# A change to a kernel

A Trainium2 kernel in raw Bass. Each change is traced through the code before it is run; then its result is given, and at the end why.

## The inputs

The reference program's inputs, by name, type and shape:

~~~text
x: float32 [6250, 256]
src: int32 [100000]
dst: int32 [100000]
L0_gnn_W: float32 [8, 256, 32]
L0_gnn_a_src: float32 [8, 32, 1]
L0_gnn_a_dst: float32 [8, 32, 1]
L0_ffn_gate_w: float32 [256, 16]
L0_ffn_gate_b: float32 [16]
L0_ffn_w1: float32 [16, 256, 512]
L0_ffn_b1: float32 [16, 512]
L0_ffn_w2: float32 [16, 512, 256]
L0_ffn_b2: float32 [16, 256]
L0_ffn_gamma: float32 [256]
L0_ffn_beta: float32 [256]
~~~

## The kernel

This version passes the check below. Parts that the changes do not touch are left out, as marked.

~~~python
from contextlib import ExitStack
import concourse.bass as bass
from concourse import mybir
from concourse.alu_op_type import AluOpType as ALU
ACT = mybir.ActivationFunctionType
AXIS_FREE = mybir.AxisListType.X
F32 = mybir.dt.float32
I32 = mybir.dt.int32
U32 = mybir.dt.uint32
BF16 = mybir.dt.bfloat16
P = 128
NODES = 6250
EDGES = 100000
HEADS, F_IN, F_OUT = 8, 256, 32
EXPERTS, HIDDEN, TOP_K = 16, 512, 2
# ... lines 16 to 20 left out
TILES = -(-NODES // P)
LAST_ROWS = NODES - (TILES - 1) * P
CHUNKS = -(-EDGES // P)
# ... lines 24 to 27 left out
ROW = F_IN + HEADS
PARTS = 4
AD = PARTS * HEADS
FAR = 2.0 ** 100
# ... lines 32 to 38 stand in the diff
assert TILES % BATCH == 0 and SLOT_TILES <= P and ROW <= 512
def build_program(nc, x, src, dst, w_gnn, a_src, a_dst, gate_w, gate_b, w1, b1, w2, b2, gamma, beta, out):
    ctx = ExitStack()
    with ctx:
        ctx.enter_context(nc.allow_non_contiguous_dma(reason="one dst per chunk, few and small"))
        def sb(name, shape, dt=F32):
            return ctx.enter_context(nc.sbuf_tensor(name, shape, dt))
        def dram(name, shape, dt=F32):
            return nc.dram_tensor(name, shape, dt, kind="Internal").ap()
        def sem(name):
            return ctx.enter_context(nc.semaphore(name))
        node_rows = dram("node_rows", [TILES * P, ROW])
        y0_rows = dram("y0_rows", [TILES * P, F_IN])
        choice_rows = dram("choice_rows", [TILES * P * TOP_K, F_IN])
        src_pad = dram("src_pad", [CHUNKS * P], I32)
# ... lines 54 to 60 stand in the diff
        region3 = sb("region3", [P, 2 * STEPS + 24 * P])
        x_all = region0[:, 0:TILES * F_IN].rearrange("p (t f) -> p t f", f=F_IN)
        w2_sb = region1[:, :]
        acc = region1[:, 0:TILES * ROW]
        acc_t = acc.rearrange("p (t c) -> p t c", c=ROW)
        over_chunks = region1[:, 0:10 * CHUNKS].rearrange("p (n c) -> p n c", c=CHUNKS)
# ... lines 67 to 73 stand in the diff
            behind += width
            return region1[0:parts, behind - width:behind]
        rows_at = 3072 + 8 * ROW
        rows_i = region2[:, rows_at:rows_at + 2 * STEP_BLOCKS * P].rearrange("p (s m) -> p s m", m=P).bitcast(I32)
# ... lines 78 to 83 left out
        beside_x = TILES * F_IN
# ... lines 85 to 90 left out
        src_idx = region3[:, STEPS:2 * STEPS].bitcast(U32)
        oh_base = 2 * STEPS
        onehot = region3[:, oh_base:oh_base + 24 * P].rearrange("p (s m) -> p s m", m=P)
# ... lines 94 to 104 stand in the diff
        iota_col = sb("iota_col", [P, 1])
        ident = sb("ident", [P, P])
        before = sb("before", [P, P])
        ones = sb("ones", [P, P])
        kcol_i = sb("kcol_i", [P, STEP_BLOCKS], I32)
# ... lines 110 to 139 left out
        rsum = sb("rsum", [P, TILES, HEADS])
        rstd_y = sb("rstd_y", [P, TILES])
# ... lines 142 to 155 stand in the diff
        cnt_f = sb("cnt_f", [P, EXPERTS])
        cnt_i = sb("cnt_i", [P, EXPERTS], I32)
        ntile = sb("ntile", [P, EXPERTS])
        incl = sb("incl", [P, EXPERTS])
# ... lines 160 to 169 stand in the diff
        gamma_bc = sb("gamma_bc", [P, F_IN])
        beta_bc = sb("beta_bc", [P, F_IN])
        bank = [ctx.enter_context(nc.psum_tensor(f"bank{i}", [P, 512], F32)) for i in range(8)]
# ... lines 173 to 179 stand in the diff
        x_tail_zero = sem("x_tail_zero")
        ends_step, chunk_out, chunk_in = sem("ends_step"), sem("chunk_out"), sem("chunk_in")
# ... lines 182 to 200 left out
        scale_ok, s_ok = sem("scale_ok"), sem("s_ok")
        late_step, late_exp, late_mm = sem("late_step"), sem("late_exp"), sem("late_mm")
# ... lines 203 to 212 stand in the diff
        xg_tr, xgt_ok = sem("xg_tr"), sem("xgt_ok")
# ... lines 214 to 217 left out
        e_norm_ok, e_x1b_ok, e_gamma_ok = sem("e_norm_ok"), sem("e_x1b_ok"), sem("e_gamma_ok")
# ... lines 219 to 240 stand in the diff
        H_OUTS = (TILES - 1) // H_GROUP + 1
        def landed(i, ring):
            return 16 * (i // ring + 1)
        def x_landed(q):
            return 16 if q < BATCHES - 1 else 32
# ... lines 246 to 271 left out
        X_BANKS, HIDT_BANKS, Y_BANKS = (0, 1), (2, 3), (6, 7)
# ... lines 273 to 282 left out
        E_TILES = (3, 6, 7, 7, 7, 7, 7, 3, 2)
# ... lines 284 to 286 left out
        E_SLOTS = 4
# ... lines 288 to 314 left out
        def sync_program(d):
# ... lines 316 to 365 left out
            for q in range(BATCHES):
# ... lines 367 to 369 left out
                while w2_at < EXPERTS and ((w2_at + 1) * FC * F_IN <= done * ROW or done == TILES):
                    d.dma_start(w2_sb.rearrange("p (x c f) -> p x c f", c=FC, f=F_IN)[:, w2_at, :, :],
# ... lines 372 to 377 stand in the diff
                    experts = experts_of(d, j)
# ... lines 379 to 413 left out
        def scalar_program(s):
            def copy(out_, in_):
                return s.activation(out_, in_, ACT.Copy)
# ... lines 417 to 421 left out
            s.wait_ge(pool_consts, POOL_CONSTS["pad"])
# ... lines 423 to 425 left out
            s.dma_start(gate_b_bc[:, :], gate_b.partition_broadcast(P)).then_inc(gate_in, 16)
# ... lines 427 to 437 stand in the diff
            def copy_h(t):
                s.wait_ge(h_mm, t + 1)
                if t >= 8 and t % H_GROUP == 0:
                    g = t // H_GROUP - 2
                    s.wait_ge(h_out[g % 2], landed(g, 2))
# ... lines 443 to 503 left out
            def norm(q):
# ... lines 505 to 511 left out
                if q >= 2:
                    s.wait_ge(y_out[q % 2], landed(q - 2, 2))
                for t in range(t0, t0 + BATCH):
                    s.activation(y_all[:, q % 2, t % BATCH, :], x_all[:, t, :], ACT.Identity,
                                 bias=shift[:, t:t + 1], scale=rstd[:, t:t + 1]).then_inc(y0_ok)
# ... lines 517 to 527 stand in the diff
            s.wait_ge(slot_step, SLOT["expert_row"])
            experts = None
            for j in range(SLOT_TILES):
# ... lines 531 to 535 left out
                for f in range(FC):
                    ins = s.activation(hidt_buf[:, j % 2, f * P:(f + 1) * P],
# ... lines 538 to 540 left out
            def y0_again(i):
                t0, n, sl = e_first[i], E_TILES[i], i % E_SLOTS
# ... lines 543 to 554 left out
            for i in range(LAST_E + 1):
                t0, n, sl = e_first[i], E_TILES[i], i % E_SLOTS
                s.wait_ge(ln_shift, BATCHES + i + 1)
                for k in range(n):
                    t = t0 + k
                    s.activation(e_y[sl][:, k, :], e_y[sl][:, k, :], ACT.Identity, bias=shift_y[:, t:t + 1],
                                 scale=rstd_y[:, t:t + 1]).then_inc(e_norm_ok)
# ... lines 562 to 569 left out
        def gpsimd_program(p):
            p.memset(pad_i[:, 0:P], 0)
            p.memset(pad_i[:, P:2 * P], -1).then_inc(pool_consts)
            p.iota(iota_row_i[:, :], [[1, P]], base=0, channel_multiplier=0)
# ... lines 574 to 581 stand in the diff
                    p.tensor_tensor(w_by_a[:, n, c, :], w_cat[:, c, 0:F_IN], a_bc[:, n, :], ALU.mult).then_inc(w_by_a_ok)
# ... lines 583 to 597 left out
            for g in range(GROUPS):
# ... lines 599 to 607 left out
                for j in range(GROUP):
# ... lines 609 to 627 stand in the diff
                p.indirect_dma_start(xg_buf[:, j % XG, :], None, y0_rows,
                                     bass.IndirectOffsetOnAxis(token_u[:, j:j + 1], 0)).then_inc(xg_in[j % XG], 16)
            p.wait_ge(slot_step, SLOT["token"])
            for q in (BATCHES - 2, BATCHES - 1):
                p.wait_ge(y_out[q % 2], landed(q, 2))
# ... lines 633 to 652 left out
        def tensor_program(pe):
# ... lines 654 to 760 left out
            def norm(q):
                def gate_logits(t):
# ... lines 763 to 766 left out
                    for c in range(KC):
                        ins = pe.matmul(lg, yt_buf[:, t % 2, c * P:(c + 1) * P], gate_sb[:, c, :], start=(c == 0),
# ... lines 769 to 771 left out
                for t in range(t0, t0 + BATCH):
# ... lines 773 to 777 left out
                    for c in range(KC):
                        ins = pe.transpose(bank[4 + t % 2][:, c * P:(c + 1) * P],
                                           y_all[:, q % 2, t % BATCH, c * P:(c + 1) * P], ident[:, :])
                    ins.then_inc(y0_tr)
# ... lines 782 to 802 stand in the diff
                    pe.wait_ge(slot_step, SLOT["dest_u"])
                if j >= 2:
                    pe.wait_ge(xgt_ok, j - 1)
                for c in range(KC):
                    ins = pe.transpose(bank[X_BANKS[j % 2]][:, c * P:(c + 1) * P],
                                       xg_buf[:, j % XG, c * P:(c + 1) * P], ident[:, :])
                ins.then_inc(xg_tr)
            def layer1(j):
# ... lines 811 to 814 left out
                for f in range(FC):
                    for c in range(KC):
                        ins = pe.matmul(bank[HIDT_BANKS[j % 2]][:, f * P:(f + 1) * P],
# ... lines 818 to 855 left out
        def vector_program(v):
# ... lines 857 to 980 left out
            for t in range(TILES):
# ... lines 982 to 991 left out
                v.tensor_scalar(xn_buf[:, t % 4, :], x_all[:, t, :], mean_var[:, t, 0:1], rstd[:, t:t + 1],
                                ALU.subtract, ALU.mult).then_inc(xn_ok)
                if t == 1:
                    attention_columns()
            v.wait_ge(ln_rstd, BATCHES)
            v.tensor_scalar(rstd_plus[:, :], rstd[:, :], 1.0, None, ALU.add).then_inc(scale_ok)
# ... lines 998 to 1006 stand in the diff
            v.tensor_tensor(attn_rest[:, 0, :, :], attn_dst[:, :, :], attn_parts[:, :, 0, :],
                            ALU.subtract).then_inc(part_step)
# ... lines 1009 to 1099 left out
            v.tensor_reduce(late_min[:, :], late[:, :], AXIS_FREE, ALU.min).then_inc(late_step)
            v.wait_ge(late_step, LATE["late_min"])
            v.tensor_scalar(late_min[:, :], late_min[:, :], neg_max[:, GROUPS:GROUPS + 1], EXP_TOP, ALU.subtract,
                            ALU.min).then_inc(late_step)
            v.wait_ge(late_mm, 2)
# ... lines 1105 to 1111 stand in the diff
                sums = rsum[:, t0:t0 + BATCH, :]
                if q == 0:
                    v.wait_ge(late_step, LATE["eps"])
                    v.wait_ge(acc_add, STEPS)
# ... lines 1116 to 1132 stand in the diff
                inverse_std(BATCHES + q + 1, q * BATCH, BATCH, rstd)
                shifts(BATCHES + q + 1, q * BATCH, BATCH, rstd, shift)
# ... lines 1135 to 1183 stand in the diff
                                rank[:, :, :].unsqueeze(1).broadcast_to([P, TOP_K, BATCH, EXPERTS]),
                                ALU.mult).then_inc(choose_step)
# ... lines 1186 to 1247 stand in the diff
                    v.wait_ge(layer1_mm, j - 1)
# ... lines 1249 to 1338 left out
~~~

## The check

Each version is built for the chip and then run in the instruction-level simulator with its race detector on. The run must end, and the outputs must be finite and agree with the reference within bounds. A version can fail by a data race, a semaphore race, a deadlock, NaN or inf, wrong values, a read of memory that it has not written, or a refusal by the build. The simulator fills memory that was never written with NaN and refuses most reads of bytes that still belong to an earlier tile. The race detector takes semaphore waits and drains, with what follows from them, as order. Queue order serves between TensorE's matmuls and transposes, except in the row-tile case below; on another engine it does not order a compute instruction's write after an earlier compute instruction's read, whatever the distance. It also counts as data races, when nothing orders them, two engines on one PSUM bank and 32-partition quadrant, reads included; two matmuls from different row tiles of one tiling mode into one bank and quadrant; and two Pool instructions in which different Q7 cores both read or both write the same 16 partitions, the cores being counted from each operand's start partition. A wait on an engine's compute instruction covers its earlier compute instructions. Most reads of SBUF or PSUM bytes last written under another tensor's name are refused, padding included.

## Change 1, to the kernel above

~~~diff
--- before.py
+++ after.py
@@ -32,7 +32,7 @@
 BATCH = 7
 BATCHES = TILES // BATCH
 SLOT_TILES = (NODES * TOP_K + EXPERTS * (P - 1)) // P
-BLOCKS = EXPERTS * TILES
+PAIRS = -(-TILES // 2)
 NO_ROW = 1 << 20
 KC = F_IN // P
 FC = HIDDEN // P
@@ -54,7 +54,6 @@
         dst_pad = dram("dst_pad", [CHUNKS * P], I32)
         dloc_rows = dram("dloc_rows", [STEP_BLOCKS * P, P], BF16)
         chunk_rows = dram("chunk_rows", [2 * CHUNKS])
-        slot_table = dram("slot_table", [(BLOCKS + 1) * P, 1], I32)
         region0 = sb("region0", [P, TILES * F_IN + 2 * BATCH * F_IN])
         region1 = sb("region1", [P, EXPERTS * FC * F_IN])
         region2 = sb("region2", [P, 7 * 1024 + 512])
@@ -67,7 +66,6 @@
         first_bc, delta_bc, iota_chunk, junk = [over_chunks[:, n, :] for n in range(4)]
         row_a, row_b, row_c, row_d = [over_chunks[0:1, n, :] for n in range(4, 8)]
         ends_i = over_chunks[0:1, 8:10, :].bitcast(I32)
-        blank = region1[0:BLOCKS // BATCH, 10 * CHUNKS:10 * CHUNKS + BATCH * P].bitcast(I32)
         behind = TILES * ROW
         def next_behind(parts, width):
             nonlocal behind
@@ -94,11 +92,22 @@
         onehot_t = region1[:, TILES * ROW:TILES * ROW + 8 * P].bitcast(BF16).rearrange(
             "p (r s m) -> p r s m", r=2, m=P)
         b2_bc = region3[:, 0:EXPERTS * F_IN]
-        cut = [0, TILES * EXPERTS, TILES * 8, TILES * 8, (TILES + 1) * EXPERTS]
-        logits, top_v, top_i, base = [
-            region0[:, beside_x + sum(cut[:n + 1]):beside_x + sum(cut[:n + 2])].rearrange("p (t e) -> p t e", e=e)
-            for n, e in enumerate((EXPERTS, 8, 8, EXPERTS))]
-        top_i = top_i.bitcast(U32)
+        cut = [0, 2 * BATCH * EXPERTS, TILES * 8, BATCH * 8, (TILES + 1) * EXPERTS, PAIRS * P // 2]
+        logits, top_v, top_i, base, pair_tables = [
+            region0[:, beside_x + sum(cut[:n + 1]):beside_x + sum(cut[:n + 2])] for n in range(5)]
+        logits = logits.rearrange("p (s t e) -> p s t e", s=2, e=EXPERTS)
+        top_v = top_v.rearrange("p (t e) -> p t e", e=8)
+        top_i = top_i.rearrange("p (t e) -> p t e", e=8).bitcast(U32)
+        base = base.rearrange("p (t e) -> p t e", e=EXPERTS)
+        pair_tables = pair_tables.bitcast(BF16).rearrange("p (s m) -> p s m", m=P)
+        tables_at = 4608
+        slot_1h = region2[:, tables_at:tables_at + 2 * BATCH * TOP_K * P // 2].bitcast(BF16).rearrange(
+            "p (s t k m) -> p s t k m", s=2, t=BATCH, m=P)
+        tables_at += 2 * BATCH * TOP_K * P // 2
+        tile_1h = region2[:, tables_at:tables_at + 2 * BATCH * TOP_K * 32].bitcast(BF16).rearrange(
+            "p (s t k m) -> p s t k m", s=2, t=BATCH, m=64)
+        tables_at += 2 * BATCH * TOP_K * 32
+        pair_tile = region2[:, tables_at:tables_at + 6 * P // 2].bitcast(BF16).rearrange("p (s m) -> p s m", m=P)
         iota_row_i = sb("iota_row_i", [P, P], I32)
         iota_row = sb("iota_row", [P, P])
         iota_col_i = sb("iota_col_i", [P, 1], I32)
@@ -142,14 +151,38 @@
         shift_y = sb("shift_y", [P, TILES])
         gate_sb = sb("gate_sb", [P, KC, EXPERTS])
         gate_b_bc = sb("gate_b_bc", [P, EXPERTS])
-        top_f = sb("top_f", [P, BATCH, TOP_K])
+        top_f = sb("top_f", [P, TOP_K, BATCH])
+        pos_i = sb("pos_i", [P, TOP_K, BATCH], I32)
+        hi_i = sb("hi_i", [P, TOP_K, BATCH], I32)
+        lo_i = sb("lo_i", [P, TOP_K, BATCH], I32)
+        lo = sb("lo", [P, 2, TOP_K, BATCH])
+        key = sb("key", [P, TOP_K, BATCH])
+        first_i = sb("first_i", [P, BATCH, EXPERTS], I32)
+        keyrow = sb("keyrow", [P, BATCH, EXPERTS, 2])
+        expert64_i = sb("expert64_i", [P, EXPERTS, 2], I32)
+        expert64 = sb("expert64", [P, EXPERTS, 2])
+        number_i = sb("number_i", [P, TOP_K], I32)
+        number = sb("number", [P, TOP_K])
+        keep = sb("keep", [P, EXPERTS, BATCH])
+        running = sb("running", [P, EXPERTS, BATCH])
+        bad_row = sb("bad_row", [P, 1])
+        iota_b = sb("iota_b", [P, P], BF16)
+        bits_i = sb("bits_i", [P, 5], I32)
+        bits = sb("bits", [P, 5])
+        pair_mask = sb("pair_mask", [P, 2 * EXPERTS])
+        expert_mask = sb("expert_mask", [P, EXPERTS])
+        pair_junk = sb("pair_junk", [P, 4, 2 * EXPERTS])
+        pair_scale = sb("pair_scale", [P, PAIRS])
+        pair_first = sb("pair_first", [P, PAIRS])
+        pair_first_i = sb("pair_first_i", [P, PAIRS], I32)
+        pair_col = sb("pair_col", [P, PAIRS])
+        expert_first = sb("expert_first", [P, 1])
+        no_row = sb("no_row", [P, SLOT_TILES])
         chosen = sb("chosen", [P, TOP_K, BATCH, EXPERTS])
-        both = sb("both", [P, BATCH, EXPERTS])
+        both = sb("both", [P, EXPERTS, BATCH])
         rank = sb("rank", [P, BATCH, EXPERTS])
         picked = sb("picked", [P, TOP_K, BATCH, EXPERTS])
         pos_f = sb("pos_f", [P, TOP_K, BATCH])
-        pos_i = sb("pos_i", [P, TOP_K, TILES], U32)
-        dest_i = sb("dest_i", [P, TILES, TOP_K], I32)
         row_ok = sb("row_ok", [P, 1])
         weight = sb("weight", [P, TOP_K, TILES])
         gap = sb("gap", [P, TILES])
@@ -160,10 +193,7 @@
         excl = sb("excl", [P, EXPERTS])
         small = sb("small", [P, 6])
         smalls = sb("smalls", [P, EXPERTS])
-        blk_i = sb("blk_i", [P, 1], U32)
         expert_row = sb("expert_row", [1, P], I32)
-        slots_i = sb("slots_i", [P, P], I32)
-        slots_f = sb("slots_f", [P, P])
         dest_u = sb("dest_u", [P, P], U32)
         token_u = sb("token_u", [P, P], U32)
         b1_col = sb("b1_col", [P, FC, EXPERTS])
@@ -173,7 +203,6 @@
         dst_pad_in, src_pad_in, ends_in = sem("dst_pad_in"), sem("src_pad_in"), sem("ends_in")
         w_gnn_in, gate_in, b1_in = sem("w_gnn_in"), sem("gate_in"), sem("b1_in")
         x_in = [sem(f"x_in{q}") for q in range(BATCHES)]
-        table_blank = sem("table_blank")
         rows_in = [sem(f"rows_in{b}") for b in range(STEP_BLOCKS)]
         w2_in, b2_in = sem("w2_in"), sem("b2_in")
         pool_consts, consts = sem("pool_consts"), sem("consts")
@@ -203,10 +232,14 @@
         y_out = [sem(f"y_out{i}") for i in range(2)]
         residual_step, y0_ok, y0_tr, y0t_ok = sem("residual_step"), sem("y0_ok"), sem("y0_tr"), sem("y0t_ok")
         gate_mm, choose_step = sem("gate_mm"), sem("choose_step")
-        total_mm, before_mm = sem("total_mm"), sem("before_mm")
+        before_mm = sem("before_mm")
         weight_step, gap_exp = sem("weight_step"), sem("gap_exp")
-        table_out, slots_in = sem("table_out"), sem("slots_in")
-        slot_step, slot_tr = sem("slot_step"), sem("slot_tr")
+        x1_ok, tile_1h_ok, tile_number_ok = sem("x1_ok"), sem("tile_1h_ok"), sem("tile_number_ok")
+        slot_1h_ok = sem("slot_1h_ok")
+        table_mm, pair_tables_ok, pair_tile_ok, slots_mm = (
+            sem("table_mm"), sem("pair_tables_ok"), sem("pair_tile_ok"), sem("slots_mm"))
+        pair_first_ok = sem("pair_first_ok")
+        slot_step, slot_tr, c_const_step = sem("slot_step"), sem("slot_tr"), sem("c_const_step")
         xg_in = [sem(f"xg_in{i}") for i in range(8)]
         yb_out = [sem(f"yb_out{i}") for i in range(3)]
         w1_in = [sem(f"w1_in{i}") for i in range(4)]
@@ -219,22 +252,27 @@
         e_mm, e_out_act, e_out_dve = sem("e_mm"), sem("e_out_act"), sem("e_out_dve")
         def at(names):
             return {name: i + 1 for i, name in enumerate(names)}
-        POOL_CONSTS = at(["pad", "iotas", "blank", "dest"])
+        POOL_CONSTS = at(["pad", "iotas", "numbers"])
         CONSTS = at(["iota_f", "consts", "far_zero", "inits"])
         TABLE = at([("count", b) for b in range(STEP_BLOCKS)] + [("step_c", b) for b in range(STEP_BLOCKS)]
                    + ["step_ci"] + [("delta", b) for b in range(STEP_BLOCKS)]
                    + ["step_t", "step_tc", "tile_row", "tfirst"])
         PART = at(["hi", "rest0", "mid", "rest1", "lo"])
         LATE = at(["late", "late_plus", "late_min", "late_top", "eps_row", "eps", "base0"])
-        RESIDUAL = at(["sums", "rsum", "gat", "x1"])
+        RESIDUAL = at(["sums", "rsum", "gat"])
         WEIGHT = at(["gap", "gap1", "weight0", "weight1"])
-        SLOT = at([f"d{i}" for i in range(13)] + ["blk", "expert_row", "slots_f", "dest_u", "tok0", "token"])
+        SLOT = at(["cnt", "cnt_i", "ntile_i", "ntile", "incl", "excl", "expert", "expert_top", "first", "first_delta",
+                   "pairs_i", "pairs_tile", "pair_col", "expert_row", "no_row", "dest_u", "tok0", "token"])
+        C_CONST = at(["bits_i0", "bits_i1", "bits", "expert_pair", "masks", "tile256", "scale"])
         CHOOSE_ONE = ([("logits", 0)] + [("top", t) for t in range(BATCH)] + [("idx", t) for t in range(BATCH)]
                       + [("topf", 0), ("chosen", 0), ("chosen", 1), ("both", 0)])
-        CHOOSE_TWO = ([("base", t) for t in range(BATCH)]
-                      + [("rank", 0), ("picked", 0), ("posf", 0), ("pos", 0)])
+        CHOOSE_TWO = [(name, 0) for name in ("running", "base", "rank", "picked", "posf", "pos", "hi", "lo_i", "lo", "key",
+                                             "first_i", "first_tile", "keyrow")]
         CHOOSE = at([(q, *name) for q in range(BATCHES)
-                     for name in CHOOSE_ONE + [("masked", 0)] * (q == BATCHES - 1) + CHOOSE_TWO])
+                     for name in CHOOSE_ONE + [("masked", 0)] * (q == BATCHES - 1) + CHOOSE_TWO
+                     + [("lo_bad", 0)] * (q == BATCHES - 1)])
+        def pairs_done(q):
+            return PAIRS if q == BATCHES - 1 else (q + 1) * BATCH // 2
         ENDS_AT, COUNT_AT, DELTA_AT, FIRST_AT = (4, 5, 6, 7, 8, 9), 14, 16, 18
         ROWS_AT = [24 + 3 * b for b in range(STEP_BLOCKS)]
         H_GROUP = 4
@@ -372,6 +410,8 @@
                                 w2[w2_at, :, :].rearrange("(c p) f -> p c f", p=P)).then_inc(w2_in, 16)
                     w2_at += 1
             d.wait_ge(slot_step, SLOT["expert_row"])
+            for q in (BATCHES - 2, BATCHES - 1):
+                d.wait_ge(y_out[q % 2], landed(q, 2))
             experts = None
             for j in range(SLOT_TILES):
                 if j % GROUP == 0:
@@ -427,11 +467,6 @@
             s.dma_start(b1_rows[:, :], b1).then_inc(b1_in, 16)
             s.dma_start(gamma_bc[:, :], gamma.partition_broadcast(P)).then_inc(b1_in, 16)
             s.dma_start(beta_bc[:, :], beta.partition_broadcast(P)).then_inc(b1_in, 16)
-            s.wait_ge(pool_consts, POOL_CONSTS["blank"])
-            s.dma_start(slot_table[0:BLOCKS * P, :].rearrange("(p n) o -> p (n o)", n=BATCH * P),
-                        blank[:, :]).then_inc(table_blank, 16)
-            s.dma_start(slot_table[BLOCKS * P:, :].rearrange("(a n) o -> a (n o)", a=1),
-                        blank[0:1, 0:P]).then_inc(table_blank, 16)
             def root(n, t0, width):
                 s.wait_ge(ln_var, n)
                 s.activation(std[:, t0:t0 + width], var_eps[:, t0:t0 + width], ACT.Sqrt).then_inc(ln_std)
@@ -517,11 +552,21 @@
                     if t > t0:
                         copy_yt(t - 1)
                 copy_yt(t0 + BATCH - 1)
+            def copy_tables(q):
+                for n in range(pairs_done(q - 1) if q else 0, pairs_done(q)):
+                    s.wait_ge(table_mm, min(2 * n + 2, TILES))
+                    rows = P if 2 * n + 1 < TILES else P // 2
+                    copy(pair_tables[0:rows, n, :],
+                         bank[n % 2][0:rows, 0:P]).then_inc(pair_tables_ok)
             root(BATCHES + 1, 0, BATCH)
             norm(0)
             for q in range(1, BATCHES):
                 root(BATCHES + q + 1, q * BATCH, BATCH)
                 norm(q)
+                if q >= 2:
+                    copy_tables(q - 2)
+            copy_tables(BATCHES - 2)
+            copy_tables(BATCHES - 1)
             s.wait_ge(weight_step, WEIGHT["gap"])
             s.activation(weight[:, 1, :], gap[:, :], ACT.Exp).then_inc(gap_exp)
             s.wait_ge(b1_col_ok, 1)
@@ -574,8 +619,8 @@
             p.iota(iota_col_i[:, :], [[0, 1]], base=0, channel_multiplier=1)
             p.iota(kcol_i[:, :], [[P, STEP_BLOCKS]], base=0, channel_multiplier=1)
             p.iota(junk.bitcast(I32), [[1, CHUNKS]], base=0, channel_multiplier=0).then_inc(pool_consts)
-            p.memset(blank[:, :], NO_ROW).then_inc(pool_consts)
-            p.iota(dest_i[:, :, :], [[2 * P, TILES], [1, TOP_K]], base=0, channel_multiplier=2).then_inc(pool_consts)
+            p.iota(expert64_i[:, :, :], [[64, EXPERTS], [1, 2]], base=0, channel_multiplier=0)
+            p.iota(number_i[:, :], [[1, TOP_K]], base=1, channel_multiplier=TOP_K).then_inc(pool_consts)
             p.wait_ge(w_gnn_in, 64)
             for n in range(2):
                 for c in range(KC):
@@ -609,19 +654,33 @@
                     k = g * GROUP + j
                     p.indirect_dma_start(gathered[g % SLOTS][:, j, :], None, node_rows,
                                          bass.IndirectOffsetOnAxis(src_idx[:, k:k + 1], 0)).then_inc(row_in[g % SLOTS], 16)
-            p.wait_ge(table_blank, 32)
-            p.wait_ge(pool_consts, POOL_CONSTS["dest"])
+            def residual_add(q):
+                p.wait_ge(residual_step, 3 * q + RESIDUAL["gat"])
+                if q == 0:
+                    p.wait_ge(s_ok, TILES)
+                for t in range(q * BATCH, (q + 1) * BATCH):
+                    p.tensor_tensor(x_all[:, t, :], acc_t[:, t, 0:F_IN], x_all[:, t, :], ALU.add).then_inc(x1_ok)
+            def choice_one_hots(q):
+                sl = q % 2
+                p.wait_ge(choose_step, CHOOSE[q, "lo_bad" if q == BATCHES - 1 else "lo", 0])
+                if q == 0:
+                    p.wait_ge(c_const_step, C_CONST["scale"])
+                p.wait_ge(tile_1h_ok, q + 1)
+                for k in range(TOP_K):
+                    ins = p.tensor_tensor(tile_1h[:, sl, :, k, 0:32], tile_1h[:, sl, :, k, 32:64],
+                                          number[:, k:k + 1].unsqueeze(2).broadcast_to([P, BATCH, 32]), ALU.mult)
+                ins.then_inc(tile_number_ok)
+                for t in range(BATCH):
+                    for k in range(TOP_K):
+                        ins = p.tensor_scalar(slot_1h[:, sl, t, k, :], iota_b[:, :], lo[:, sl, k, t:t + 1], None,
+                                              ALU.is_equal)
+                    ins.then_inc(slot_1h_ok)
+            for q in range(2):
+                residual_add(q)
             for q in range(BATCHES):
-                p.wait_ge(choose_step, CHOOSE[q, "pos", 0])
-                for t in range(q * BATCH, (q + 1) * BATCH):
-                    rows = P if t < TILES - 1 else LAST_ROWS
-                    for k in range(TOP_K):
-                        p.indirect_dma_start(slot_table, bass.IndirectOffsetOnAxis(pos_i[0:rows, k, t:t + 1], 0),
-                                             dest_i[0:rows, t, k:k + 1], None).then_inc(table_out, 16)
-            p.wait_ge(slot_step, SLOT["blk"])
-            p.wait_ge(table_out, 16 * TILES * TOP_K)
-            p.indirect_dma_start(slots_i[:, :], None, slot_table.rearrange("(b s) o -> b (s o)", s=P),
-                                 bass.IndirectOffsetOnAxis(blk_i[:, :], 0)).then_inc(slots_in, 16)
+                if q + 2 < BATCHES:
+                    residual_add(q + 2)
+                choice_one_hots(q)
             def gather(j):
                 if j >= XG:
                     p.wait_ge(xg_tr, j - XG + 1)
@@ -782,21 +841,45 @@
                     if t > t0:
                         gate_logits(t - 1)
                 gate_logits(t0 + BATCH - 1)
+            def choice_tables(q):
+                pe.wait_ge(tile_number_ok, q + 1)
+                for t in range(q * BATCH, (q + 1) * BATCH):
+                    n, i = t // 2, t % BATCH
+                    pe.wait_ge(slot_1h_ok, t + 1)
+                    if n >= 2:
+                        pe.wait_ge(pair_tables_ok, n - 1)
+                    for k in range(TOP_K):
+                        ins = pe.matmul(bank[n % 2][t % 2 * 64:t % 2 * 64 + 64, 0:P],
+                                        tile_1h[:, q % 2, i, k, :], slot_1h[:, q % 2, i, k, :], start=(k == 0),
+                                        stop=(k == TOP_K - 1))
+                    ins.then_inc(table_mm)
             norm(0)
             for q in range(BATCHES):
                 pe.wait_ge(choose_step, CHOOSE[q, "masked" if q == BATCHES - 1 else "both", 0])
                 if q >= 1:
                     pe.wait_ge(choose_step, CHOOSE[q - 1, "rank", 0])
-                flat = both[:, :, :].rearrange("p t e -> p (t e)")
-                pe.matmul(bank[7][:, 0:BATCH * EXPERTS], ones[:, :], flat, start=True, stop=True).then_inc(total_mm)
+                flat = both[:, :, :].rearrange("p e t -> p (e t)")
+                pe.matmul(bank[7][:, 0:BATCH * EXPERTS], ones[:, :], flat, start=True, stop=(q == 0))
+                if q >= 1:
+                    pe.matmul(bank[7][:, 0:BATCH * EXPERTS].rearrange("p (e t) -> p e t", t=BATCH)[:, :, 0], ones[0:1, :],
+                              base[0:1, q * BATCH, :], start=False, stop=True)
                 pe.matmul(bank[6][:, 0:BATCH * EXPERTS], before[:, :], flat, start=True, stop=True).then_inc(before_mm)
                 if q + 1 < BATCHES:
                     norm(q + 1)
-            pe.wait_ge(slot_step, SLOT["d12"])
+                if q >= 1:
+                    choice_tables(q - 1)
+            choice_tables(BATCHES - 1)
+            pe.wait_ge(slot_step, SLOT["expert_top"])
             pe.wait_ge(late_step, LATE["eps"])
-            pe.transpose(bank[0][0:1, 0:P], small[:, 5:6], ident[:, :]).then_inc(slot_tr)
-            pe.wait_ge(slot_step, SLOT["slots_f"])
-            pe.transpose(bank[1][:, 0:P], slots_f[:, :], ident[:, :]).then_inc(slot_tr)
+            pe.wait_ge(choose_step, CHOOSE[BATCHES - 1, "logits", 0])
+            pe.transpose(bank[2][0:1, 0:P], small[:, 1:2], ident[:, :]).then_inc(slot_tr)
+            pe.wait_ge(choose_step, CHOOSE[BATCHES - 1, "rank", 0])
+            for n in range(PAIRS):
+                rows = P if 2 * n + 1 < TILES else P // 2
+                pe.wait_ge(pair_tables_ok, n + 1)
+                pe.wait_ge(pair_tile_ok, n + 1)
+                pe.matmul(bank[6][:, 0:SLOT_TILES], pair_tables[0:rows, n, :], pair_tile[0:rows, n % 6, 0:SLOT_TILES],
+                          start=(n == 0), stop=(n == PAIRS - 1)).then_inc(slots_mm)
             def transpose_x(j):
                 pe.wait_ge(xg_in[j % XG], landed(j, XG))
                 if j == 0:
@@ -998,9 +1081,35 @@
             v.scalar_tensor_tensor(shift[:, :], mean_var[:, :, 0], -1.0, rstd[:, :], ALU.mult,
                                    ALU.mult).then_inc(scale_ok)
             v.wait_ge(table_step, TABLE["tfirst"])
-            v.wait_ge(table_blank, 32)
             for t in range(0, TILES, BATCH):
                 v.memset(acc[:, t * ROW:(t + BATCH) * ROW], 0.0).then_inc(acc_zero)
+            v.wait_ge(pool_consts, POOL_CONSTS["numbers"])
+            v.tensor_copy(iota_b[:, :], iota_row[:, :])
+            v.tensor_copy(expert64[:, :, :], expert64_i[:, :, :])
+            v.tensor_copy(number[:, :], number_i[:, :])
+            v.memset(keep[:, :, :], 1.0).then_inc(c_const_step)
+            for n, shift_by in enumerate((6, 5, 1, 0)):
+                ins = v.tensor_scalar(bits_i[:, n:n + 1], iota_col_i[:, :], shift_by, None, ALU.arith_shift_right)
+            ins.then_inc(c_const_step)
+            v.wait_ge(c_const_step, C_CONST["bits_i1"])
+            v.memset(keep[:, :, 0:1], 0.0)
+            v.tensor_scalar(bad_row[:, :], row_ok[:, :], -1.0, -2.0 * P, ALU.add, ALU.mult)
+            for n, last_bits in ((1, 1), (2, EXPERTS - 1), (3, 1)):
+                v.tensor_scalar(bits_i[:, n:n + 1], bits_i[:, n:n + 1], last_bits, None, ALU.bitwise_and)
+            v.tensor_scalar(bits_i[:, 4:5], bits_i[:, 0:1], 4, None, ALU.logical_shift_left).then_inc(c_const_step)
+            v.wait_ge(c_const_step, C_CONST["bits"])
+            v.tensor_copy(bits[:, :], bits_i[:, :]).then_inc(c_const_step)
+            v.wait_ge(c_const_step, C_CONST["expert_pair"])
+            v.tensor_tensor(bits[:, 4:5], bits[:, 4:5], bits[:, 2:3], ALU.add)
+            v.tensor_scalar(expert_mask[:, :], iota_row[:, 0:EXPERTS], bits[:, 2:3], None, ALU.is_equal)
+            v.tensor_scalar(pair_scale[:, :], iota_row[:, 0:PAIRS], 2.0, bits[:, 0:1], ALU.mult,
+                            ALU.add).then_inc(c_const_step)
+            v.wait_ge(c_const_step, C_CONST["masks"])
+            v.tensor_scalar(pair_mask[:, :], iota_row[:, 0:2 * EXPERTS], bits[:, 4:5], None, ALU.is_equal)
+            v.tensor_scalar(pair_scale[:, :], pair_scale[:, :], float(2 * P), float(2 * P - 1), ALU.mult,
+                            ALU.add).then_inc(c_const_step)
+            v.wait_ge(c_const_step, C_CONST["tile256"])
+            v.tensor_scalar(pair_scale[:, :], pair_scale[:, :], bits[:, 1:2], 1.0, ALU.mult, ALU.add).then_inc(c_const_step)
             v.wait_ge(ad_ok, TILES)
             v.tensor_copy(attn_parts[:, :, 0, :], attn_dst[:, :, :]).then_inc(part_step)
             v.wait_ge(part_step, PART["hi"])
@@ -1105,7 +1214,7 @@
             v.tensor_scalar(eps_row[:, :], bank[0][0:1, 0:P], SUM_EPS, None, ALU.mult).then_inc(late_step)
             v.wait_ge(late_mm, 3)
             v.tensor_copy(eps_bc[:, :], bank[1][:, 0:TILES]).then_inc(late_step)
-            v.tensor_scalar(base[:, 0, :], iota_row[:, 0:EXPERTS], float(TILES * P), None, ALU.mult).then_inc(late_step)
+            v.memset(base[:, 0, :], 0.0).then_inc(late_step)
             def residual(q):
                 t0 = q * BATCH
                 hv = acc_t[:, t0:t0 + BATCH, 0:F_IN].rearrange("p t (h o) -> p t h o", o=F_OUT)
@@ -1116,17 +1225,14 @@
                 v.tensor_tensor(sums, acc_t[:, t0:t0 + BATCH, F_IN:ROW],
                                 eps_bc[:, t0:t0 + BATCH].unsqueeze(2).broadcast_to([P, BATCH, HEADS]),
                                 ALU.add).then_inc(residual_step)
-                v.wait_ge(residual_step, 4 * q + RESIDUAL["sums"])
+                v.wait_ge(residual_step, 3 * q + RESIDUAL["sums"])
                 v.reciprocal(sums, sums).then_inc(residual_step)
-                v.wait_ge(residual_step, 4 * q + RESIDUAL["rsum"])
+                v.wait_ge(residual_step, 3 * q + RESIDUAL["rsum"])
                 v.tensor_tensor(hv, hv, sums.unsqueeze(3).broadcast_to([P, BATCH, HEADS, F_OUT]),
                                 ALU.mult).then_inc(residual_step)
-                v.wait_ge(residual_step, 4 * q + RESIDUAL["gat"])
-                if q == 0:
-                    v.wait_ge(s_ok, TILES)
-                v.tensor_tensor(x_all[:, t0:t0 + BATCH, :], acc_t[:, t0:t0 + BATCH, 0:F_IN],
-                                x_all[:, t0:t0 + BATCH, :], ALU.add).then_inc(residual_step)
-                v.wait_ge(residual_step, 4 * q + RESIDUAL["x1"])
+            def stats_c(q):
+                t0 = q * BATCH
+                v.wait_ge(x1_ok, t0 + BATCH)
                 tile_stats(TILES, t0, BATCH, lambda t: x_all[:, t, :])
                 var_plus_eps(TILES, t0, BATCH)
             def shift_c(q):
@@ -1135,49 +1241,48 @@
             def choose(q):
                 t0 = q * BATCH
                 v.wait_ge(gate_mm, t0 + BATCH)
-                v.tensor_tensor(logits[:, t0:t0 + BATCH, :],
+                v.tensor_tensor(logits[:, q % 2, :, :],
                                 bank[2 + q % 2][:, 0:BATCH * EXPERTS].rearrange("p (t e) -> p t e", e=EXPERTS),
                                 gate_b_bc[:, :].unsqueeze(1).broadcast_to([P, BATCH, EXPERTS]),
                                 ALU.add).then_inc(choose_step)
                 v.wait_ge(choose_step, CHOOSE[q, "logits", 0])
                 for t in range(t0, t0 + BATCH):
-                    v.max(top_v[:, t, :], logits[:, t, :]).then_inc(choose_step)
+                    v.max(top_v[:, t, :], logits[:, q % 2, t - t0, :]).then_inc(choose_step)
                 for t in range(t0, t0 + BATCH):
                     v.wait_ge(choose_step, CHOOSE[q, "top", t - t0])
-                    v.max_index(top_i[:, t, :], top_v[:, t, :], logits[:, t, :]).then_inc(choose_step)
+                    v.max_index(top_i[:, t - t0, :], top_v[:, t, :], logits[:, q % 2, t - t0, :]).then_inc(choose_step)
                 v.wait_ge(choose_step, CHOOSE[q, "idx", BATCH - 1])
-                v.tensor_copy(top_f[:, :, :], top_i[:, t0:t0 + BATCH, 0:TOP_K]).then_inc(choose_step)
+                v.tensor_copy(top_f[:, :, :].rearrange("p k t -> p t k"), top_i[:, :, 0:TOP_K]).then_inc(choose_step)
                 v.wait_ge(choose_step, CHOOSE[q, "topf", 0])
                 if q >= 1:
                     v.wait_ge(before_mm, q)
                 for k in range(TOP_K):
                     v.tensor_tensor(chosen[:, k, :, :],
                                     iota_row[:, 0:EXPERTS].unsqueeze(1).broadcast_to([P, BATCH, EXPERTS]),
-                                    top_f[:, :, k:k + 1].broadcast_to([P, BATCH, EXPERTS]),
+                                    top_f[:, k, :].unsqueeze(2).broadcast_to([P, BATCH, EXPERTS]),
                                     ALU.is_equal).then_inc(choose_step)
                 v.wait_ge(choose_step, CHOOSE[q, "chosen", 1])
-                v.tensor_tensor(both[:, :, :], chosen[:, 0, :, :], chosen[:, 1, :, :], ALU.add).then_inc(choose_step)
+                v.tensor_tensor(both[:, :, :].rearrange("p e t -> p t e"), chosen[:, 0, :, :], chosen[:, 1, :, :], ALU.add).then_inc(choose_step)
                 if q == BATCHES - 1:
                     v.wait_ge(choose_step, CHOOSE[q, "both", 0])
-                    v.tensor_scalar(both[:, BATCH - 1, :], both[:, BATCH - 1, :], row_ok[:, :], None,
+                    v.tensor_scalar(both[:, :, BATCH - 1], both[:, :, BATCH - 1], row_ok[:, :], None,
                                     ALU.mult).then_inc(choose_step)
             def slots(q):
                 t0 = q * BATCH
-                v.wait_ge(total_mm, q + 1)
+                sl = q % 2
+                v.wait_ge(before_mm, q + 1)
                 if q == 0:
                     v.wait_ge(late_step, LATE["base0"])
-                for t in range(t0, t0 + BATCH):
-                    if t > t0:
-                        v.wait_ge(choose_step, CHOOSE[q, "base", t - t0 - 1])
-                    elif q > 0:
-                        v.wait_ge(choose_step, CHOOSE[q - 1, "base", BATCH - 1])
-                    o = (t - t0) * EXPERTS
-                    v.tensor_tensor(base[:, t + 1, :], base[:, t, :], bank[7][:, o:o + EXPERTS],
-                                    ALU.add).then_inc(choose_step)
-                v.wait_ge(choose_step, CHOOSE[q, "base", BATCH - 1])
-                v.wait_ge(before_mm, q + 1)
+                    v.wait_ge(c_const_step, C_CONST["scale"])
+                v.tensor_tensor_scan(running[:, :, :].rearrange("p e t -> p (e t)"),
+                                     keep[:, :, :].rearrange("p e t -> p (e t)"), bank[7][:, 0:BATCH * EXPERTS], 0.0,
+                                     ALU.mult, ALU.add).then_inc(choose_step)
+                v.wait_ge(choose_step, CHOOSE[q, "running", 0])
+                v.tensor_copy(base[:, t0 + 1:t0 + BATCH + 1, :],
+                              running[:, :, :].rearrange("p e t -> p t e")).then_inc(choose_step)
+                v.wait_ge(choose_step, CHOOSE[q, "base", 0])
                 v.tensor_tensor(rank[:, :, :], base[:, t0:t0 + BATCH, :],
-                                bank[6][:, 0:BATCH * EXPERTS].rearrange("p (t e) -> p t e", e=EXPERTS),
+                                bank[6][:, 0:BATCH * EXPERTS].rearrange("p (e t) -> p t e", t=BATCH),
                                 ALU.add).then_inc(choose_step)
                 v.wait_ge(choose_step, CHOOSE[q, "rank", 0])
                 v.tensor_tensor(picked[:, :, :, :], chosen[:, :, :, :],
@@ -1186,62 +1291,109 @@
                 v.wait_ge(choose_step, CHOOSE[q, "picked", 0])
                 v.tensor_reduce(pos_f[:, :, :], picked[:, :, :, :], AXIS_FREE, ALU.add).then_inc(choose_step)
                 v.wait_ge(choose_step, CHOOSE[q, "posf", 0])
-                v.tensor_copy(pos_i[:, :, t0:t0 + BATCH], pos_f[:, :, :]).then_inc(choose_step)
+                v.tensor_copy(pos_i[:, :, :], pos_f[:, :, :]).then_inc(choose_step)
+                v.wait_ge(choose_step, CHOOSE[q, "pos", 0])
+                v.tensor_scalar(hi_i[:, :, :], pos_i[:, :, :], 7, None, ALU.arith_shift_right).then_inc(choose_step)
+                v.tensor_scalar(lo_i[:, :, :], pos_i[:, :, :], P - 1, None, ALU.bitwise_and).then_inc(choose_step)
+                if q >= 2:
+                    v.wait_ge(slot_1h_ok, (q - 1) * BATCH)
+                v.wait_ge(choose_step, CHOOSE[q, "lo_i", 0])
+                v.tensor_copy(lo[:, sl, :, :], lo_i[:, :, :]).then_inc(choose_step)
+                v.scalar_tensor_tensor(key[:, :, :], top_f[:, :, :], 64.0, hi_i[:, :, :], ALU.mult,
+                                       ALU.add).then_inc(choose_step)
+                v.tensor_copy(first_i[:, :, :], base[:, t0:t0 + BATCH, :]).then_inc(choose_step)
+                v.wait_ge(choose_step, CHOOSE[q, "first_i", 0])
+                v.tensor_scalar(first_i[:, :, :], first_i[:, :, :], 7, None, ALU.arith_shift_right).then_inc(choose_step)
+                v.wait_ge(choose_step, CHOOSE[q, "first_tile", 0])
+                v.tensor_tensor(keyrow[:, :, :, :], first_i[:, :, :].unsqueeze(3).broadcast_to([P, BATCH, EXPERTS, 2]),
+                                expert64[:, :, :].unsqueeze(1).broadcast_to([P, BATCH, EXPERTS, 2]),
+                                ALU.add).then_inc(choose_step)
+                if q == BATCHES - 1:
+                    v.wait_ge(choose_step, CHOOSE[q, "lo", 0])
+                    v.tensor_scalar(lo[:, sl, :, BATCH - 1], lo[:, sl, :, BATCH - 1], bad_row[:, :], None,
+                                    ALU.add).then_inc(choose_step)
+                v.wait_ge(choose_step, CHOOSE[q, "keyrow", 0])
+                if q >= 2:
+                    v.wait_ge(table_mm, (q - 1) * BATCH)
+                for k in range(TOP_K):
+                    ins = v.tensor_tensor(tile_1h[:, sl, :, k, 32:64], keyrow[:, :, :, :].rearrange("p t e d -> p t (e d)"),
+                                          key[:, k, :].unsqueeze(2).broadcast_to([P, BATCH, 32]), ALU.is_equal)
+                ins.then_inc(tile_1h_ok)
+            def pair_firsts(q):
+                for n in range(pairs_done(q - 1) if q else 0, pairs_done(q)):
+                    if n >= 4:
+                        v.wait_ge(pair_first_ok, n - 3)
+                    v.scalar_tensor_tensor(pair_junk[:, n % 4, :], base[:, 2 * n:2 * n + 2, :].rearrange("p t e -> p (t e)"),
+                                           1.0, pair_mask[:, :], ALU.mult, ALU.mult,
+                                           accum_out=pair_first[:, n:n + 1]).then_inc(pair_first_ok)
             residual(0)
+            residual(1)
+            stats_c(0)
             shift_c(0)
+            residual(2)
             for q in range(BATCHES):
-                if q + 1 < BATCHES:
-                    residual(q + 1)
                 choose(q)
                 if q + 1 < BATCHES:
+                    stats_c(q + 1)
                     shift_c(q + 1)
                 slots(q)
+                if q + 3 < BATCHES:
+                    residual(q + 3)
+                if q + 1 < BATCHES:
+                    pair_firsts(q)
             v.tensor_tensor(gap[:, :], top_v[:, :, 1], top_v[:, :, 0], ALU.subtract).then_inc(weight_step)
+            v.tensor_scalar(cnt_f[:, :], base[:, TILES, :], float(P - 1), None, ALU.add).then_inc(slot_step)
+            v.wait_ge(slot_step, SLOT["cnt"])
+            v.tensor_copy(cnt_i[:, :], cnt_f[:, :]).then_inc(slot_step)
+            v.wait_ge(slot_step, SLOT["cnt_i"])
+            v.tensor_scalar(cnt_i[:, :], cnt_i[:, :], 7, None, ALU.arith_shift_right).then_inc(slot_step)
+            v.wait_ge(slot_step, SLOT["ntile_i"])
+            v.tensor_copy(ntile[:, :], cnt_i[:, :]).then_inc(slot_step)
+            v.wait_ge(slot_step, SLOT["ntile"])
+            v.tensor_tensor_scan(incl[:, :], ones[:, 0:EXPERTS], ntile[:, :], 0.0, ALU.mult, ALU.add).then_inc(slot_step)
+            v.wait_ge(slot_step, SLOT["incl"])
+            v.tensor_tensor(excl[:, :], incl[:, :], ntile[:, :], ALU.subtract).then_inc(slot_step)
+            v.tensor_scalar(smalls[:, :], incl[:, :], iota_col[:, :], 0.0, ALU.is_le, ALU.add,
+                            accum_out=small[:, 0:1]).then_inc(slot_step)
+            v.wait_ge(slot_step, SLOT["expert"])
+            v.tensor_scalar(small[:, 1:2], small[:, 0:1], float(EXPERTS - 1), None, ALU.min).then_inc(slot_step)
+            pair_firsts(BATCHES - 1)
+            v.scalar_tensor_tensor(smalls[:, :], excl[:, :], 1.0, expert_mask[:, :], ALU.mult, ALU.mult,
+                                   accum_out=expert_first[:, :]).then_inc(slot_step)
+            v.wait_ge(slot_step, SLOT["first"])
+            v.tensor_tensor(expert_first[:, :], expert_first[:, :], bits[:, 3:4], ALU.add).then_inc(slot_step)
+            v.wait_ge(pair_first_ok, PAIRS)
+            v.tensor_copy(pair_first_i[:, :], pair_first[:, :]).then_inc(slot_step)
+            v.wait_ge(slot_step, SLOT["pairs_i"])
+            v.tensor_scalar(pair_first_i[:, :], pair_first_i[:, :], 7, None, ALU.arith_shift_right).then_inc(slot_step)
+            v.wait_ge(slot_step, SLOT["pairs_tile"])
+            v.tensor_scalar(pair_col[:, :], pair_first_i[:, :], expert_first[:, :], None, ALU.add).then_inc(slot_step)
+            v.wait_ge(slot_step, SLOT["pair_col"])
+            for n in range(PAIRS):
+                if n >= 6:
+                    v.wait_ge(slots_mm, n - 5)
+                v.tensor_scalar(pair_tile[:, n % 6, 0:SLOT_TILES], iota_b[:, 0:SLOT_TILES], pair_col[:, n:n + 1],
+                                pair_scale[:, n:n + 1], ALU.is_equal, ALU.mult).then_inc(pair_tile_ok)
+            v.wait_ge(slot_tr, 1)
+            v.tensor_copy(expert_row[:, :], bank[2][0:1, 0:P]).then_inc(slot_step)
+            v.wait_ge(slots_mm, PAIRS)
+            v.tensor_scalar(no_row[:, :], bank[6][:, 0:SLOT_TILES], 0.0, float(NO_ROW + 2 * P + 1), ALU.is_equal,
+                            ALU.mult).then_inc(slot_step)
+            v.wait_ge(slot_step, SLOT["no_row"])
+            v.scalar_tensor_tensor(dest_u[:, 0:SLOT_TILES], bank[6][:, 0:SLOT_TILES], -float(2 * P + 1), no_row[:, :],
+                                   ALU.add, ALU.add).then_inc(slot_step)
+            v.wait_ge(slot_step, SLOT["dest_u"])
+            v.tensor_scalar(token_u[:, 0:SLOT_TILES], dest_u[:, 0:SLOT_TILES], 1, None,
+                            ALU.logical_shift_right).then_inc(slot_step)
+            v.wait_ge(slot_step, SLOT["tok0"])
+            v.tensor_scalar(token_u[:, 0:SLOT_TILES], token_u[:, 0:SLOT_TILES], float(NODES - 1), None,
+                            ALU.min).then_inc(slot_step)
             v.wait_ge(gap_exp, 1)
             v.tensor_scalar(gap[:, :], weight[:, 1, :], 1.0, None, ALU.add).then_inc(weight_step)
             v.wait_ge(weight_step, WEIGHT["gap1"])
             v.reciprocal(weight[:, 0, :], gap[:, :]).then_inc(weight_step)
             v.wait_ge(weight_step, WEIGHT["weight0"])
             v.tensor_tensor(weight[:, 1, :], weight[:, 1, :], weight[:, 0, :], ALU.mult).then_inc(weight_step)
-            v.wait_ge(choose_step, CHOOSE[BATCHES - 1, "base", BATCH - 1])
-            v.tensor_tensor(cnt_f[:, :], base[:, TILES, :], base[:, 0, :], ALU.subtract).then_inc(slot_step)
-            v.wait_ge(slot_step, SLOT["d0"])
-            v.tensor_scalar(cnt_f[:, :], cnt_f[:, :], float(P - 1), None, ALU.add).then_inc(slot_step)
-            v.wait_ge(slot_step, SLOT["d1"])
-            v.tensor_copy(cnt_i[:, :], cnt_f[:, :]).then_inc(slot_step)
-            v.wait_ge(slot_step, SLOT["d2"])
-            v.tensor_scalar(cnt_i[:, :], cnt_i[:, :], 7, None, ALU.arith_shift_right).then_inc(slot_step)
-            v.wait_ge(slot_step, SLOT["d3"])
-            v.tensor_copy(ntile[:, :], cnt_i[:, :]).then_inc(slot_step)
-            v.wait_ge(slot_step, SLOT["d4"])
-            v.tensor_tensor_scan(incl[:, :], ones[:, 0:EXPERTS], ntile[:, :], 0.0, ALU.mult, ALU.add).then_inc(slot_step)
-            v.wait_ge(slot_step, SLOT["d5"])
-            v.tensor_tensor(excl[:, :], incl[:, :], ntile[:, :], ALU.subtract).then_inc(slot_step)
-            v.tensor_scalar(smalls[:, :], incl[:, :], iota_col[:, :], 0.0, ALU.is_le, ALU.add,
-                            accum_out=small[:, 0:1]).then_inc(slot_step)
-            v.wait_ge(slot_step, SLOT["d7"])
-            v.scalar_tensor_tensor(smalls[:, :], iota_row[:, 0:EXPERTS], small[:, 0:1], excl[:, :], ALU.is_equal,
-                                   ALU.mult, accum_out=small[:, 1:2]).then_inc(slot_step)
-            v.wait_ge(slot_step, SLOT["d8"])
-            v.tensor_tensor(small[:, 2:3], iota_col[:, :], small[:, 1:2], ALU.subtract).then_inc(slot_step)
-            v.wait_ge(slot_step, SLOT["d9"])
-            v.scalar_tensor_tensor(small[:, 3:4], small[:, 0:1], float(TILES), small[:, 2:3], ALU.mult,
-                                   ALU.add).then_inc(slot_step)
-            v.wait_ge(slot_step, SLOT["d10"])
-            v.tensor_scalar(small[:, 4:5], small[:, 3:4], float(BLOCKS), None, ALU.min).then_inc(slot_step)
-            v.tensor_scalar(small[:, 5:6], small[:, 0:1], float(EXPERTS - 1), None, ALU.min).then_inc(slot_step)
-            v.wait_ge(slot_step, SLOT["d11"])
-            v.tensor_copy(blk_i[:, :], small[:, 4:5]).then_inc(slot_step)
-            v.wait_ge(slot_tr, 1)
-            v.tensor_copy(expert_row[:, :], bank[0][0:1, 0:P]).then_inc(slot_step)
-            v.wait_ge(slots_in, 16)
-            v.tensor_copy(slots_f[:, :], slots_i[:, :]).then_inc(slot_step)
-            v.wait_ge(slot_tr, 2)
-            v.tensor_copy(dest_u[:, :], bank[1][:, 0:P]).then_inc(slot_step)
-            v.wait_ge(slot_step, SLOT["dest_u"])
-            v.tensor_scalar(token_u[:, :], dest_u[:, :], 1, None, ALU.logical_shift_right).then_inc(slot_step)
-            v.wait_ge(slot_step, SLOT["tok0"])
-            v.tensor_scalar(token_u[:, :], token_u[:, :], float(NODES - 1), None, ALU.min).then_inc(slot_step)
             def copy_xt(j):
                 v.wait_ge(xg_tr, j + 1)
                 if j >= 2:
~~~

### Trace

1. Hunks in order.
   - `BLOCKS` goes and `PAIRS` = 25 comes (TILES 49, BATCH 7, BATCHES 7, SLOT_TILES 113, LAST_ROWS 106).
   - `slot_table` and `blank` go.
   - The area beside x is recut: logits, top_v, top_i, base, `pair_tables`. region2 from 4608 takes `slot_1h`, `tile_1h`, `pair_tile`.
   - New small tensors and semaphores appear, and the step names change.
   - Sync gains `y_out` waits. ACT loses the blank DMAs and gains `copy_tables`.
   - Pool takes the residual add and the one-hots, and loses the scatter.
   - PE gains a K=1 add into bank 7, `choice_tables` (banks 0, 1) and a slots matmul (bank 6).
   - DVE gains constants, a scan, keys and the pair work.

2. Space. Beside x: 224+392+56+800+1600 = 3072 words, against 2·7·256 = 3584. region2: slot_1h 1792 words to 6400, tile_1h 896 to 7296, pair_tile 384 to 7680, and the region is 7·1024+512 = 7680. It fits exactly. Separate tensors grow by about 3 KiB; the whole SBUF total cannot be formed from the printed lines.

3. Counters. c_const_step increments: keep, shifts, left shift, copy, pair_scale, pair_scale, pair_scale = 7, matching C_CONST. POOL_CONSTS: pad, junk, number = 3. slot_step increments run cnt to token in the order of SLOT, 18. choose_step in `slots` runs running, base, rank, picked, posf, pos, hi, lo_i, lo, key, first_i, first_tile, keyrow, then lo_bad at q=6: the order of the list. RESIDUAL is 3 a batch and the factors are 3.

4. Constants. Is `keep` zeroed before the ones land? `wait_ge(c_const_step, C_CONST["bits_i1"])` = 2 comes after both increments, so the write is ordered. For partition p: bit 6 is tile parity, bit 5 the flag row, bits 1–4 the expert, bit 0 the delta; `bits[:,4]` becomes 16·parity+expert. pair_scale is 1 on number rows and (2n+parity+1)·256 on flag rows, at most 50·256, exact in bf16. `number` is 1+2p+k, at most 256, exact too.

5. Running base. Bank 7 gets ones×both with `start=True`; at q≥1 the K=1 matmul adds base[7q] at columns of t=0 with `start=False`. The Trainium skill's PSUM page says such a write adds where the bit is set, and the first matmul set all 112 columns. The scan with keep 0 at t=0 restarts each expert. `base[0:1, q*BATCH]` was written by slots(q-1), "base", before the "rank" awaited. The scan has one PSUM input, which is allowed. K=1 and K=128 are different tile sizes, both starting at row 0, so not two row tiles of one tiling mode.

6. Bank 6/7 reuse: the next matmuls wait for `CHOOSE[q - 1, "rank", 0]`, which follows the running read. `total_mm` is replaced by before_mm, carried by the later PE instruction. `both` is rewritten after `before_mm` ≥ q.

7. Values. key = 64e + pos>>7; keyrow = 64e + d + base>>7. A tile adds at most 128 tokens to an expert, so d in {0,1} suffices, and 49 < 64. bad_row = (0−1)·(−256) = 256 puts invalid rows outside iota_b. Column = excl + base>>7 + d. A filled slot sums 1+2p+k+256(t+1); minus 257 gives 256t+2p+k. An empty slot gives −257+NO_ROW+257 = NO_ROW. A d=1 column falling on another expert's tile carries only zeros. Correct.

8. Double buffers. slots(2) rewrites slot 0 of lo after `slot_1h_ok` ≥ 7 and of tile_1h after `table_mm` ≥ 7: batch 0 is finished by Pool and PE. At q=6: 35, batches 0–4. Pool's writes of tile_1h and slot_1h follow `tile_1h_ok` ≥ q+1, hence those waits. Pool reads lo at q=6 after "lo_bad". key, first_i and keyrow are rewritten after later DVE waits such as "logits" that cover their readers.

9. Table banks. Pair n writes bank n%2, 64 partitions per tile; even and odd tiles clear different quadrants. From n=2 PE waits `pair_tables_ok` ≥ n−1, so ACT has copied n−2. ACT waits `table_mm` ≥ 2n+2, and 49 for n=24, where 64 rows are copied and 64 read. Earlier DVE reads of banks 0 and 1 (eps) precede base0, awaited in slots(0).

10. Deadlock? ACT runs norm(0), norm(1), norm(2), copy_tables(0); PE runs norm(2), choice_tables(0). Tile 4 (n=2) needs the copy of pair 0, which ACT reaches once PE has ended norm(2). Tile 6 needs pair 1. DVE slots(2) needs table_mm 7; its earlier choose(2) needs only norm(2). Middle trip: choice_tables(4) at PE q=5 reaches n=17, needing 16 copies, from copy_tables(4) after ACT norm(6), whose PE part is already issued. slots(6) needs table_mm 35, which PE does before its q=6 matmuls. It moves.

11. Pool against DVE: Pool does adds 0, 1, 2, hots 0, add 3, hots 1. stats_c(1) needs add 1. stats_c(2) in trip 1 needs add 2, placed before hots(0). stats_c(3) in trip 2 needs hots(0), whose inputs come from slots(0). At the end add(6) follows hots(3), and slots(3) precedes stats_c(6). No cycle.

12. The moved residual add: x_all is now written by Pool after "gat" and, first trip, `s_ok` ≥ TILES. Earlier DVE reads of x are covered by the DVE wait. x1_ok ≥ t0+7 gates the statistics, and norms follow them. Which signal lets w2 overwrite acc is left out.

13. Removed `table_blank` waits: the blank bytes and their DMAs are gone too, so the acc memset still follows "tfirst".

14. Tail. Bank 2 transpose waits for "logits" of batch 6, and batch 6 used bank 2. Slots matmul in bank 6 waits the last "rank". pair_tile has 6 slots: write n waits slots_mm ≥ n−5, PE waits pair_tile_ok ≥ n+1. transpose_x waits "dest_u", after DVE's reads of banks 2 and 6, so X, HIDT and Y banks are free. Pool gathers after "token", beyond slots_mm 25.

15. Is there a race of expert-weight loads with pair_tile? Sync waits expert_row, which DVE issues before `wait_ge(slots_mm, PAIRS)`. Whether the weight buffer reaches word 4608 of region2 is decided in left-out lines; nothing printed shows an overlap. The added y_out waits count 48 and 64, equal to Pool's.

16. Operands: Pool touches only SBUF, pointer scalars are fp32 `[P, 1]`, and bit operations are on int32 or uint32. dest_u columns past 113 are not used by the printed loops.

17. Weighing: no fault follows from the printed lines. The riskiest new access is the two-slot tile_1h rewrite, closed by `v.wait_ge(table_mm, (q - 1) * BATCH)`; what remains is the hidden placement in region2. The forecast is that the version passes.

Verdict before the run: it passes the check (chance of passing: 77 in 100).

### Result

The version passed the check. It also gave the right result on a Trainium2 chip.

## Why change 1 passed

A near version failed with a data race:

~~~text
PsumBankConflict: PSUM bank conflict (core 0): Activation READ(bank0) and the earlier PE WRITE(bank0) both use PSUM bank 0, partitions 0-31, and nothing orders them: the earlier instruction is PE instruction #3970 and engine Activation is only synchronized with PE instructions through #3960.
Prior Instruction I-25032 :  PE Matmult out=[dt.float32@bank0_set+384:[[512, 64], [1, 128]]] in=[dt.bfloat16@region2_set+10880:[[15360, 128], [1, 128]], dt.bfloat16@region2_set+13632:[[15360, 128], [1, 64]]] start_tensor_calc=False stop_tensor_calc=True tile_size=(128, 64) tile_position=(0, 0)  update:S[table_mm]++1
[cut]
~~~

From that version to this one (the hunks that bear on the fault; 3 others are left out):

~~~diff
--- before.py
+++ after.py
@@ -558,5 +558,5 @@
                     rows = P if 2 * n + 1 < TILES else P // 2
                     copy(pair_tables[0:rows, n, :],
-                         bank[n // 4 % 2][0:rows, n % 4 * P:(n % 4 + 1) * P]).then_inc(pair_tables_ok)
+                         bank[n % 2][0:rows, 0:P]).then_inc(pair_tables_ok)
             root(BATCHES + 1, 0, BATCH)
             norm(0)
@@ -847,8 +847,8 @@
                     n, i = t // 2, t % BATCH
                     pe.wait_ge(slot_1h_ok, t + 1)
-                    if n >= 8:
-                        pe.wait_ge(pair_tables_ok, n - 7)
+                    if n >= 2:
+                        pe.wait_ge(pair_tables_ok, n - 1)
                     for k in range(TOP_K):
-                        ins = pe.matmul(bank[n // 4 % 2][t % 2 * 64:t % 2 * 64 + 64, n % 4 * P:(n % 4 + 1) * P],
+                        ins = pe.matmul(bank[n % 2][t % 2 * 64:t % 2 * 64 + 64, 0:P],
                                         tile_1h[:, q % 2, i, k, :], slot_1h[:, q % 2, i, k, :], start=(k == 0),
                                         stop=(k == TOP_K - 1))
~~~

The change could most easily have broken in PSUM banks 0 and 1, where ScalarE copies pair tables out while TensorE writes later ones. TensorE writes pair n to `bank[n % 2][t % 2 * 64:t % 2 * 64 + 64, 0:P]` only after `pe.wait_ge(pair_tables_ok, n - 1)`, so pair n-2, the bank's last user, is already copied. ScalarE reads pair n after `s.wait_ge(table_mm, min(2 * n + 2, TILES))`, when its tiles (one for the last pair, else two) are written; TensorE may meanwhile write pair n+1, which lies in the other bank.

The near version put four pairs into one bank, `bank[n // 4 % 2]`, at columns `n % 4 * P`, and waited only from `n >= 8`. The matmul in the message writes bank 0 at column 384, which fits pairs 3, 11 and 19; its operands, at tile index 6 in half 0 of `slot_1h` and `tile_1h`, make it tile 6, so pair 3. The unordered ScalarE read is likely the copy of one of pairs 0 to 2: different columns, same bank, same partitions 0-31.

The deciding rule is in the Trainium skill's PSUM page and in the message: two engines must be ordered per bank and 32-partition quadrant, and disjoint columns do not help. On the chip that page reports an error and wrong data; the near version there is not run.

The trace in hindsight. The forecast was right. Step 9 decided it: it pairs "Pair n writes bank n%2" with the wait of n−1 copies, which orders every reuse of a bank. It does not say that four pairs in one bank would collide, and step 17 names the tile_1h rewrite as the riskiest access, whereas the near version failed in the table banks. Steps 12 and 15 left the w2 load over acc and the reach of the weight buffers in region2 to left-out lines, and step 2 left the SBUF total open. The pass settles all three for the simulator and the build, and the right result on the chip agrees with it.

To carry over. When a change lets ScalarE drain PSUM tables while TensorE writes later ones, check that every write TensorE may have in flight during a copy goes to another bank or quadrant; other columns of the same bank do not separate them.
